# A change to a kernel

A Trainium2 kernel in raw Bass. Each change is traced through the code before it is run; then its result is given, and at the end why.

## The inputs

The reference program's inputs, by name, type and shape:

~~~text
L0_attn_x: float32 [8, 512, 512]
L0_attn_W: float32 [512, 512]
L0_attn_target_W: float32 [512, 512]
L0_attn_delta_W: float32 [512, 512]
L0_ffn_W_syn: float32 [2048, 512]
L0_ffn_b_syn: float32 [2048]
L0_ffn_W_out: float32 [512, 2048]
L0_ffn_b_out: float32 [512]
L0_ffn_gamma: float32 [512]
L0_ffn_beta: float32 [512]
~~~

## The kernel

This version passes the check below.

~~~python
import concourse.bass as bass
from concourse import mybir
from contextlib import ExitStack
FP32 = mybir.dt.float32
FP16 = mybir.dt.float16
I32 = mybir.dt.int32
ALU = mybir.AluOpType
ACT = mybir.ActivationFunctionType
AX = mybir.AxisListType.X
P = 128
TOK, D, N = 4096, 512, 2048
TILES = TOK // P
PAIRS = TILES // 2
KD = D // P
KN = N // P
QB = 4
HALF = N // 2
NZ = 256
BANK = 512
TOPK = max(1, int(N * (1.0 - 0.9)))
LN_EPS = 1e-5
H_LIMIT = 16384.0
X_SCALE = 512.0
U_SCALE = X_SCALE * X_SCALE
VAR_EPS = LN_EPS * X_SCALE * X_SCALE
ROUNDS = 5
SPREAD = 1.2965
MIDDLE = TOPK - 4.5
SIGN_MID = 2 * MIDDLE - N
SLOPE = 0.9 / (2 * N * 0.1755)
DAMP = 0.4
GATE = 8.5
T_MIN = 1e-18
LOWEST = -3.0e38
L_SEL, L_MM3, L_LN2, L_OUT = 4, 5, 6, 7
A_LN1, A_MM1 = 2, 3
FIRST, LAST = -A_MM1, TILES - 1 + L_OUT
ZS, XS, OS, CS = 6, 9, 3, ROUNDS
def live(t):
    return 0 <= t < TILES
def upto(t):
    return min(max(t + 1, 0), TILES)
def postln_kernel(nc, x, xT, wT, dwT, w_synT, b_syn, w_outT, b_out, gamma, beta, out):
    ctx = ExitStack()
    with ctx:
        def sb(name, shape, dt=FP32):
            return ctx.enter_context(nc.sbuf_tensor(name, shape, dt))
        def pb(name, shape, dt=FP32):
            return ctx.enter_context(nc.psum_tensor(name, shape, dt))
        def sem(name):
            return ctx.enter_context(nc.semaphore(name))
        def wait(eng, s, value):
            if value > 0:
                eng.wait_ge(s, value)
        t_syn = sb("t_syn", [P, KD, N], FP16)
        t_out = sb("t_out", [P, KN, D], FP16)
        weff = sb("weff", [P, KD, D])
        bias_z = sb("bias_z", [P, N])
        vecs = sb("vecs", [P, 3, D])
        bout_s, gamma_s, beta_s = vecs[:, 0, :], vecs[:, 1, :], vecs[:, 2, :]
        ones = sb("ones", [P, P])
        place = sb("place", [P, 8])
        cst = sb("cst", [P, 4])
        xT_sb = sb("xT_sb", [P, 2, KD, 2 * P])
        x1s = sb("x1s", [P, XS, D])
        x1b = sb("x1b", [P, 2, D])
        x1g = sb("x1g", [P, 2, D])
        xh = sb("xh", [P, 2, 2, D], FP16)
        xhT = sb("xhT", [P, 2, 2 * KD, P], FP16)
        z_sb = sb("z_sb", [P, ZS, N])
        w_sb = sb("w_sb", [P, N])
        hh = sb("hh", [P, 2, 2, N], FP16)
        hT = sb("hT", [P, 2, 2, KN, P], FP16)
        junk = sb("junk", [P, 2, N], FP16)
        junk_ln = sb("junk_ln", [P, 3, D], FP16)
        y_sb = sb("y_sb", [P, 2, D])
        sums = sb("sums", [P, 2, 2])
        nmean = sb("nmean", [P, 2, 2])
        ss = sb("ss", [P, 2, 3])
        var = sb("var", [P, 2, 3])
        rs = sb("rs", [P, 2, 3])
        b3 = sb("b3", [P, 2])
        t_col = sb("t_col", [P, CS])
        ng = sb("ng", [P, CS])
        dev = sb("dev", [P, 2, CS])
        signs = sb("signs", [P, CS])
        tmp = sb("tmp", [P, 8, CS])
        start = sb("start", [P, 4])
        m8 = sb("m8", [P, 2, 8])
        pick = sb("pick", [P, 2, 8])
        thr = sb("thr", [P, 2])
        hit = sb("hit", [P, 2])
        ok = sb("ok", [P, 2])
        flag = sb("flag", [1, 1], I32)
        psyn = sb("psyn", [P, KD])
        nsyn = sb("nsyn", [P, 1])
        pout = sb("pout", [P, KD])
        wsum = sb("wsum", [P, KD])
        wmean = sb("wmean", [P, KD])
        part = sb("part", [P, 3])
        part_out = sb("part_out", [P, 1])
        sc = sb("sc", [P, 20])
        b_in = sb("b_in", [P, KN])
        b_sq = sb("b_sq", [P, KN])
        z_ps = pb("z_ps", [P, 2, HALF])
        u_ps = pb("u_ps", [P, BANK])
        o_ps = [pb(f"o_ps{k}", [P, BANK]) for k in range(OS)]
        neg = hT[:, 0, 0, :, :].rearrange("p k t -> p (k t)")
        syn_in = [z_sb[:, k, :] for k in range(KD)]
        out_in = [z_sb[:, KD + k, :] for k in range(2)] + \
                 [hh[:, k, :, :].rearrange("p h n -> p (h n)").bitcast(FP32) for k in range(2)]
        dw_in = w_sb[:, :].rearrange("p (k n) -> p k n", k=KD)
        ident = y_sb[:, 0, 0:P]
        x_loaded = [sem(f"x_loaded{j}") for j in range(2)]
        weff_loaded = sem("weff_loaded")
        syn_loaded = [sem(f"syn_loaded{k}") for k in range(KD)]
        out_loaded = [sem(f"out_loaded{k}") for k in range(KD)]
        vec_loaded = sem("vec_loaded")
        bsyn_loaded = sem("bsyn_loaded")
        b_loaded = sem("b_loaded")
        stored = [sem(f"stored{j}") for j in range(2)]
        pool_setup = sem("pool_setup")
        consts_made = sem("consts_made")
        weff_made = sem("weff_made")
        vecs_made = sem("vecs_made")
        abs_summed = sem("abs_summed")
        nnz_summed = sem("nnz_summed")
        part_summed = sem("part_summed")
        sums_ready = sem("sums_ready")
        scaled = sem("scaled")
        t_syn_made = sem("t_syn_made")
        t_out_made = sem("t_out_made")
        setup_step = sem("setup_step")
        b_norm2 = sem("b_norm2")
        b_norm = sem("b_norm")
        sigma_var = sem("sigma_var")
        sigma_step = sem("sigma_step")
        u_ready = sem("u_ready")
        sq_done = [sem(f"sq_done{k}") for k in range(3)]
        neg_means = sem("neg_means")
        ln_var = sem("ln_var")
        rs_ready = sem("rs_ready")
        b3_ready = sem("b3_ready")
        x1_ready = sem("x1_ready")
        x_hi = sem("x_hi")
        x_lo = sem("x_lo")
        xT_done = [sem(f"xT_done{j}") for j in range(2)]
        z_ready = sem("z_ready")
        z_evac = sem("z_evac")
        t_reset = sem("t_reset")
        counted = sem("counted")
        update_step = sem("update_step")
        updated = sem("updated")
        masked = sem("masked")
        max8_done = sem("max8_done")
        thr_made = sem("thr_made")
        selected = sem("selected")
        flag_ready = sem("flag_ready")
        flag_read = sem("flag_read")
        h_made = sem("h_made")
        h_hi = sem("h_hi")
        h_lo = sem("h_lo")
        hiT = [sem(f"hiT{j}") for j in range(2)]
        loT = [sem(f"loT{j}") for j in range(2)]
        x1b_made = sem("x1b_made")
        x1g_made = sem("x1g_made")
        m3_done = sem("m3_done")
        r_made = sem("r_made")
        centred = sem("centred")
        v_made = sem("v_made")
        y_ready = sem("y_ready")
        def ln_no(s):
            return s + A_LN1 + 1
        def mean_no(s):
            return s - L_LN2 + 1
        def counts_to(s):
            return sum(upto(s - r) for r in range(ROUNDS))
        block = ctx.enter_context(nc.Block())
        @block.sync
        def _(sp):
            xT_v = xT.rearrange("(k p) t -> p k t", p=P)
            out_v = out.rearrange("(t p) d -> p t d", p=P)
            syn_v = w_synT.rearrange("(k p) n -> p k n", p=P)
            outw_v = w_outT.rearrange("(k p) d -> p k d", p=P)
            def load(pair):
                j = pair % 2
                wait(sp, u_ready, 2 * pair - 2)
                sp.dma_start(xT_sb[:, j, :, :], xT_v[:, :, pair * 2 * P:(pair + 1) * 2 * P]).then_inc(x_loaded[j], 16)
            sp.dma_start(weff[:, :, :], wT.rearrange("(k p) n -> p k n", p=P)).then_inc(weff_loaded, 16)
            sp.dma_start(dw_in, dwT.rearrange("(k p) n -> p k n", p=P)).then_inc(weff_loaded, 16)
            load(0)
            for k in range(KD):
                sp.dma_start(syn_in[k], syn_v[:, k, :]).then_inc(syn_loaded[k], 16)
            sp.dma_start(b_in[:, :], b_syn.rearrange("(p a) -> p a", p=P)).then_inc(b_loaded, 16)
            sp.dma_start(bias_z[:, :], b_syn.rearrange("(a n) -> a n", a=1).broadcast_to([P, N]))\
                .then_inc(bsyn_loaded, 16)
            load(1)
            for k in range(KD):
                dst = out_in[k].rearrange("p (c d) -> p c d", d=D)
                sp.dma_start(dst, outw_v[:, QB * k:QB * (k + 1), :]).then_inc(out_loaded[k], 16)
            for k, src in enumerate((b_out, gamma, beta)):
                sp.dma_start(vecs[:, k, :], src.rearrange("(a n) -> a n", a=1).broadcast_to([P, D])).then_inc(vec_loaded, 16)
            def transpose_x(t):
                j = t % 2
                sp.wait_ge(x_hi, t + 1)
                sp.wait_ge(x_lo, t + 1)
                wait(sp, z_ready, 2 * t - 2)
                sp.dma_start_transpose(out=xhT[:, j, :, :], in_=xh[:, j, :, :].rearrange("p h d -> p (h d)"))\
                    .then_inc(xT_done[j], 16)
            def transpose_hi(t):
                j = t % 2
                sp.wait_ge(h_hi, t + 1)
                wait(sp, m3_done, t - 1)
                sp.dma_start_transpose(out=hT[:, j, 0, :, :], in_=hh[:, j, 0, :]).then_inc(hiT[j], 16)
            def transpose_lo(t):
                j = t % 2
                sp.wait_ge(h_lo, t + 1)
                wait(sp, m3_done, t - 1)
                sp.dma_start_transpose(out=hT[:, j, 1, :, :], in_=hh[:, j, 1, :]).then_inc(loT[j], 16)
            def store(t):
                j = t % 2
                sp.wait_ge(y_ready, t + 1)
                sp.dma_start(out_v[:, t:t + 1, :], y_sb[:, j:j + 1, :]).then_inc(stored[j], 16)
            for s in range(FIRST, LAST + 1):
                if live(s - L_MM3):
                    transpose_lo(s - L_MM3)
                if s % 2 and 2 <= (s + 5) // 2 < PAIRS:
                    load((s + 5) // 2)
                if live(s + A_LN1):
                    transpose_x(s + A_LN1)
                if live(s - L_OUT):
                    store(s - L_OUT)
                if live(s - L_SEL):
                    transpose_hi(s - L_SEL)
            for j in range(2):
                sp.wait_ge(stored[j], 16 * (TILES // 2))
        @block.gpsimd
        def _(pool):
            g = nc.gpsimd
            made = 0
            for ap, value in ((ident, 0.0), (ones[:, :], 1.0), (cst[:, 0:3], -0.5), (cst[:, 3:4], 0.5),
                              (sums[:, :, :], 0.0), (ss[:, :, :], 0.0), (nmean[:, :, :], 0.0), (t_col[:, :], 0.0),
                              (ng[:, :], 0.0), (dev[:, :, :], 0.0), (signs[:, :], 0.0)):
                g.memset(ap, value).then_inc(pool_setup, 1)
                made += 1
            for k in range(8):
                g.memset(place[:, k:k + 1], float(N - 2 * (TOPK - 1 - k))).then_inc(pool_setup, 1)
                made += 1
            pool.wait_ge(pool_setup, made)
            g.affine_select(out=ident, in_=ident, compare_op=ALU.not_equal, fill=1.0, base=0,
                            pattern=[[-1, P]], channel_multiplier=1).then_inc(consts_made, 1)
            pool.wait_ge(consts_made, 1)
            def bias_norm():
                pool.wait_ge(b_norm2, 1)
                g.tensor_tensor(sc[:, 3:4], sc[:, 16:17], cst[:, 3:4], ALU.pow).then_inc(b_norm, 1)
            def scale_vecs():
                pool.wait_ge(vec_loaded, 48)
                g.tensor_scalar(vecs[:, :, :], vecs[:, :, :], X_SCALE, None, ALU.mult).then_inc(vecs_made, 1)
            def sigma():
                pool.wait_ge(sigma_var, 1)
                g.tensor_tensor(start[:, 0:1], sc[:, 14:15], cst[:, 3:4], ALU.pow).then_inc(sigma_step, 1)
                pool.wait_ge(sigma_step, 1)
                g.tensor_scalar(start[:, 1:2], start[:, 0:1], SPREAD, sc[:, 18:19], ALU.mult, ALU.add).then_inc(sigma_step, 1)
                g.tensor_scalar(start[:, 2:3], start[:, 0:1], -SLOPE, None, ALU.mult).then_inc(sigma_step, 1)
                pool.wait_ge(sigma_step, 3)
            def means(s):
                j, d, e = s % 2, s - L_LN2, s - L_OUT
                wait(pool, r_made, upto(d))
                wait(pool, v_made, upto(e))
                wait(pool, sq_done[1], upto(d - 2))
                wait(pool, sq_done[2], upto(e - 2))
                g.tensor_scalar(nmean[:, j, :], sums[:, j, :], -1.0 / D, None, ALU.mult).then_inc(neg_means, 1)
            def scales(s):
                j, a, d, e = s % 2, s + A_LN1, s - L_LN2, s - L_OUT
                wait(pool, sq_done[0], upto(a))
                wait(pool, sq_done[1], upto(d))
                wait(pool, sq_done[2], upto(e))
                g.tensor_scalar(var[:, j, :], ss[:, j, :], 1.0 / D, VAR_EPS, ALU.mult, ALU.add).then_inc(ln_var, 1)
                pool.wait_ge(ln_var, ln_no(s))
                g.tensor_tensor(rs[:, j, :], var[:, j, :], cst[:, 0:3], ALU.pow).then_inc(rs_ready, 1)
                if live(e):
                    pool.wait_ge(rs_ready, ln_no(s))
                    g.tensor_tensor(b3[:, j:j + 1], nmean[:, j, 1:2], rs[:, j, 2:3], ALU.mult).then_inc(b3_ready, 1)
            def add_bout(t):
                pool.wait_ge(x1_ready, t + 1)
                wait(pool, r_made, t - 1)
                g.tensor_tensor(x1b[:, t % 2, :], x1s[:, t % XS, :], bout_s, ALU.add).then_inc(x1b_made, 1)
            def add_beta(t):
                wait(pool, v_made, t - 1)
                g.tensor_tensor(x1g[:, t % 2, :], x1s[:, t % XS, :], beta_s, ALU.add).then_inc(x1g_made, 1)
            steps_made = [0]
            def step(ins):
                steps_made[0] += 1
                ins.then_inc(update_step, 1)
                return steps_made[0]
            def update(s):
                new, old = dev[:, s % 2, :], dev[:, (s + 1) % 2, :]
                q = [tmp[:, k, :] for k in range(8)]
                pool.wait_ge(counted, counts_to(s - 1))
                wait(pool, selected, upto(s - L_SEL - 1))
                made_dev = step(g.tensor_scalar(new, signs[:, :], SIGN_MID, None, ALU.add))
                pool.wait_ge(update_step, made_dev)
                crossed = step(g.tensor_tensor(q[0], new, old, ALU.mult))
                squared = step(g.tensor_tensor(q[1], new, new, ALU.mult))
                pool.wait_ge(update_step, crossed)
                damp = step(g.tensor_scalar(q[2], q[0], 0.0, -DAMP, ALU.is_lt, ALU.mult))
                pool.wait_ge(update_step, squared)
                far = step(g.tensor_scalar(q[3], q[1], GATE ** 2, None, ALU.is_gt))
                pool.wait_ge(update_step, damp)
                less = step(g.tensor_tensor(q[4], q[2], ng[:, :], ALU.mult))
                pool.wait_ge(update_step, far)
                moved = step(g.tensor_tensor(q[5], q[3], new, ALU.mult))
                pool.wait_ge(update_step, less)
                slope = step(g.tensor_tensor(ng[:, :], ng[:, :], q[4], ALU.add))
                pool.wait_ge(update_step, max(slope, moved))
                by = step(g.tensor_tensor(q[6], q[5], ng[:, :], ALU.mult))
                pool.wait_ge(update_step, by)
                at = step(g.tensor_tensor(q[7], t_col[:, :], q[6], ALU.add))
                pool.wait_ge(update_step, at)
                g.tensor_scalar(t_col[:, :], q[7], T_MIN, None, ALU.max).then_inc(updated, 1)
                pool.wait_ge(updated, s)
            def reset(t):
                c = t % CS
                step(g.tensor_copy(t_col[:, c:c + 1], start[:, 1:2]))
                step(g.tensor_copy(ng[:, c:c + 1], start[:, 2:3]))
                last = step(g.memset(dev[:, t % 2, c:c + 1], 0.0))
                pool.wait_ge(update_step, last)
            for s in range(FIRST, LAST + 1):
                if s == -1:
                    bias_norm()
                if s == 0:
                    sigma()
                if 1 <= s <= TILES + ROUNDS - 2:
                    update(s)
                if live(s):
                    reset(s)
                if live(s + A_LN1) or live(s - L_LN2) or live(s - L_OUT):
                    scales(s)
                l, d = s + 1 - L_MM3, s + 1 - L_LN2
                if s == 2:
                    scale_vecs()
                if live(s - L_SEL):
                    pool.wait_ge(h_made, s - L_SEL + 1)
                if live(l):
                    if l == 0:
                        pool.wait_ge(vecs_made, 1)
                    add_bout(l)
                if live(d):
                    add_beta(d)
                if live(d) or live(d - 1):
                    means(s + 1)
        @block.scalar
        def _(act):
            a_ = nc.scalar
            for k in range(KD):
                act.wait_ge(syn_loaded[k], 16)
                wait(act, abs_summed, k - 1)
                a_.activation(junk[:, k % 2, :], syn_in[k], ACT.Abs, accum_out=psyn[:, k:k + 1]).then_inc(abs_summed, 1)
            def sum_out(k):
                act.wait_ge(out_loaded[k], 16)
                act.wait_ge(nnz_summed, 1)
                act.wait_ge(abs_summed, KD + k - 1)
                a_.activation(junk[:, k % 2, :], out_in[k], ACT.Abs, accum_out=pout[:, k:k + 1]).then_inc(abs_summed, 1)
            def sum_nnz():
                act.wait_ge(t_syn_made, KD)
                act.wait_ge(abs_summed, KD)
                a_.activation(junk[:, 0, 0:KD * NZ].rearrange("p (k n) -> p k n", k=KD), t_syn[:, :, 0:NZ], ACT.Square,
                              accum_out=nsyn[:, :]).then_inc(nnz_summed, 1)
            def square1(s, t):
                act.wait_ge(u_ready, t + 1)
                wait(act, ln_var, ln_no(s - 2))
                wait(act, sq_done[0], t)
                a_.activation(junk_ln[:, 0, :], u_ps[:, :], ACT.Square, scale=1.0 / X_SCALE,
                              accum_out=ss[:, s % 2, 0:1]).then_inc(sq_done[0], 1)
            def square2(s, t):
                act.wait_ge(neg_means, mean_no(s))
                act.wait_ge(r_made, t + 1)
                wait(act, ln_var, ln_no(s - 2))
                wait(act, sq_done[1], t)
                a_.activation(junk_ln[:, 1, :], o_ps[t % OS][:, :], ACT.Square, bias=nmean[:, s % 2, 0:1],
                              accum_out=ss[:, s % 2, 1:2]).then_inc(sq_done[1], 1)
            def square3(s, t):
                act.wait_ge(neg_means, mean_no(s))
                act.wait_ge(v_made, t + 1)
                wait(act, ln_var, ln_no(s - 2))
                wait(act, sq_done[2], t)
                a_.activation(junk_ln[:, 2, :], o_ps[t % OS][:, :], ACT.Square, bias=nmean[:, s % 2, 1:2],
                              accum_out=ss[:, s % 2, 2:3]).then_inc(sq_done[2], 1)
            done = [0]
            def count(t, r):
                if r == 0:
                    act.wait_ge(z_evac, 2 * t + 2)
                    wait(act, updated, t)
                    bias = start[:, 1:2]
                else:
                    act.wait_ge(updated, t + r)
                    bias = t_col[:, t % CS:t % CS + 1]
                if t == 0 and r == 0:
                    act.wait_ge(sigma_step, 3)
                    act.wait_ge(abs_summed, 2 * KD)
                wait(act, counted, done[0] - 1)
                a_.activation(junk[:, done[0] % 2, :], z_sb[:, t % ZS, :], ACT.Sign, bias=bias,
                              scale=-1.0, accum_out=signs[:, t % CS:t % CS + 1]).then_inc(counted, 1)
                done[0] += 1
            def ln1_out(s, t):
                act.wait_ge(rs_ready, ln_no(s))
                wait(act, x1g_made, t - XS + 1)
                a_.activation(x1s[:, t % XS, :], u_ps[:, :], ACT.Copy, scale=rs[:, s % 2, 0:1]).then_inc(x1_ready, 1)
            def hi_x(t):
                act.wait_ge(x1_ready, t + 1)
                wait(act, xT_done[t % 2], 16 * (t // 2))
                a_.activation(xh[:, t % 2, 0, :], x1s[:, t % XS, :], ACT.Copy).then_inc(x_hi, 1)
            def ln3_out(s, t):
                act.wait_ge(b3_ready, t + 1)
                wait(act, stored[t % 2], 16 * (t // 2))
                a_.activation(y_sb[:, t % 2, :], o_ps[t % OS][:, :], ACT.Identity, bias=b3[:, s % 2:s % 2 + 1],
                              scale=rs[:, s % 2, 2:3]).then_inc(y_ready, 1)
            def hi_h(t):
                act.wait_ge(h_made, t + 1)
                wait(act, h_lo, t - 1)
                wait(act, hiT[t % 2], 16 * (t // 2))
                a_.activation(hh[:, t % 2, 0, :], z_sb[:, t % ZS, :], ACT.Copy).then_inc(h_hi, 1)
            for s in range(FIRST, LAST + 1):
                m, f, n = s, s - L_SEL, s + 1
                if live(f):
                    count(f, 4)
                if live(s - 3):
                    count(s - 3, 3)
                if live(s + A_LN1):
                    ln1_out(s, s + A_LN1)
                    hi_x(s + A_LN1)
                if live(s - L_OUT):
                    ln3_out(s, s - L_OUT)
                if live(s - 2):
                    count(s - 2, 2)
                if live(s - 1):
                    count(s - 1, 1)
                if live(f):
                    hi_h(f)
                if s == -1:
                    sum_nnz()
                if s in (-1, 0):
                    sum_out(2 * s + 2)
                    sum_out(2 * s + 3)
                if live(m):
                    count(m, 0)
                if live(n + A_LN1):
                    square1(n, n + A_LN1)
                if live(n - L_LN2):
                    square2(n, n - L_LN2)
                if live(n - L_OUT):
                    square3(n, n - L_OUT)
        @block.vector
        def _(dve):
            v = nc.vector
            nstep = [0]
            def link(ins):
                nstep[0] += 1
                ins.then_inc(setup_step, 1)
                dve.wait_ge(setup_step, nstep[0])
            def ternary(dst, src, hi, lo, done, k):
                wait(dve, done, k)
                part_neg = neg[:, 0:src.shape[-1]]
                link(v.tensor_scalar(part_neg, src, lo, None, ALU.is_lt))
                v.scalar_tensor_tensor(dst, src, hi, part_neg, ALU.is_gt, ALU.subtract).then_inc(done, 1)
            def first_weights():
                dve.wait_ge(weff_loaded, 32)
                link(v.tensor_tensor(weff[:, :, :], weff[:, :, :], dw_in, ALU.add))
                dve.wait_ge(consts_made, 1)
                for k in range(KD):
                    at = weff[:, k, k * P:(k + 1) * P]
                    v.tensor_tensor(at, at, ident, ALU.add).then_inc(setup_step, 1)
                nstep[0] += KD
                dve.wait_ge(setup_step, nstep[0])
                for k in range(KD):
                    v.tensor_scalar(weff[:, k, :], weff[:, k, :], U_SCALE, None, ALU.mult, ALU.add,
                                    accum_out=wsum[:, k:k + 1]).then_inc(setup_step, 1)
                nstep[0] += KD
                dve.wait_ge(setup_step, nstep[0])
                link(v.tensor_scalar(wmean[:, :], wsum[:, :], -1.0 / D, None, ALU.mult))
                for k in range(KD):
                    v.tensor_scalar(weff[:, k, :], weff[:, k, :], wmean[:, k:k + 1], None, ALU.add).then_inc(weff_made, 1)
            def first_sums():
                dve.wait_ge(b_loaded, 16)
                v.tensor_reduce(part[:, 1:2], b_in[:, :], AX, ALU.add).then_inc(setup_step, 1)
                nstep[0] += 1
                link(v.tensor_tensor(b_sq[:, :], b_in[:, :], b_in[:, :], ALU.mult))
                link(v.tensor_reduce(part[:, 2:3], b_sq[:, :], AX, ALU.add))
                dve.wait_ge(abs_summed, KD)
                v.tensor_reduce(part[:, 0:1], psyn[:, :], AX, ALU.add).then_inc(part_summed, 1)
                dve.wait_ge(sums_ready, 1)
                link(v.tensor_scalar(sc[:, 0:1], o_ps[0][:, 0:1], 1.0 / (N * D), None, ALU.mult))
                link(v.tensor_scalar(sc[:, 1:2], sc[:, 0:1], 1e-8, 0.5, ALU.add, ALU.mult))
                link(v.tensor_scalar(sc[:, 2:3], sc[:, 1:2], -1.0, None, ALU.mult))
                v.tensor_copy(sc[:, 16:17], o_ps[0][:, 2:3]).then_inc(b_norm2, 1)
                link(v.tensor_scalar(sc[:, 17:18], o_ps[0][:, 1:2], 1.0 / N, None, ALU.mult))
            def scaling():
                dve.wait_ge(b_norm, 1)
                link(v.scalar_tensor_tensor(sc[:, 4:5], sc[:, 0:1], float(D), sc[:, 3:4], ALU.mult, ALU.add))
                link(v.tensor_scalar(sc[:, 4:5], sc[:, 4:5], 1e-20, None, ALU.max))
                link(v.tensor_scalar(sc[:, 5:6].bitcast(I32), sc[:, 4:5].bitcast(I32), 0x7F800000, None,
                                     ALU.bitwise_and))
                link(v.reciprocal(sc[:, 6:7], sc[:, 5:6]))
                link(v.tensor_scalar(sc[:, 6:7], sc[:, 6:7], H_LIMIT, None, ALU.mult))
                link(v.tensor_scalar(sc[:, 7:8], sc[:, 0:1], sc[:, 6:7], 1.0 / X_SCALE, ALU.mult, ALU.mult))
                dve.wait_ge(bsyn_loaded, 16)
                link(v.tensor_scalar(bias_z[:, :], bias_z[:, :], sc[:, 6:7], None, ALU.mult))
            def spread():
                link(v.tensor_scalar(sc[:, 18:19], sc[:, 17:18], sc[:, 6:7], None, ALU.mult))
                link(v.tensor_scalar(sc[:, 12:13], sc[:, 16:17], sc[:, 6:7], 1.0 / N, ALU.mult, ALU.mult))
                link(v.tensor_scalar(sc[:, 13:14], sc[:, 18:19], sc[:, 18:19], None, ALU.mult))
                link(v.scalar_tensor_tensor(sc[:, 12:13], sc[:, 12:13], sc[:, 6:7], sc[:, 13:14], ALU.mult, ALU.subtract))
                link(v.tensor_scalar(sc[:, 12:13], sc[:, 12:13], 0.0, None, ALU.max))
                link(v.tensor_scalar(sc[:, 13:14], sc[:, 7:8], sc[:, 7:8], X_SCALE * X_SCALE / NZ, ALU.mult, ALU.mult))
                dve.wait_ge(sums_ready, 2)
                v.scalar_tensor_tensor(sc[:, 14:15], o_ps[1][:, 0:1], sc[:, 13:14], sc[:, 12:13], ALU.mult, ALU.add)\
                    .then_inc(sigma_var, 1)
            def out_part():
                dve.wait_ge(abs_summed, 2 * KD)
                v.tensor_reduce(part_out[:, :], pout[:, :], AX, ALU.add).then_inc(part_summed, 1)
            def out_scale():
                dve.wait_ge(sums_ready, 3)
                link(v.tensor_scalar(sc[:, 8:9], o_ps[2][:, 0:1], 1.0 / (N * D), None, ALU.mult))
                link(v.tensor_scalar(sc[:, 9:10], sc[:, 8:9], 1e-8, 0.5, ALU.add, ALU.mult))
                link(v.tensor_scalar(sc[:, 10:11], sc[:, 9:10], -1.0, None, ALU.mult))
                link(v.tensor_scalar(sc[:, 11:12], sc[:, 5:6], sc[:, 8:9], X_SCALE / H_LIMIT, ALU.mult, ALU.mult))
            def out_weights(k):
                ternary(t_out[:, QB * k:QB * (k + 1), :].rearrange("p c d -> p (c d)"), out_in[k],
                        sc[:, 9:10], sc[:, 10:11], t_out_made, k)
            def lo_h(t):
                j = t % 2
                dve.wait_ge(h_hi, t + 1)
                wait(dve, loT[j], 16 * (t // 2))
                v.tensor_tensor(hh[:, j, 1, :], z_sb[:, t % ZS, :], hh[:, j, 0, :], ALU.subtract).then_inc(h_lo, 1)
            def below(t):
                dve.wait_ge(updated, t + ROUNDS - 1)
                wait(dve, max8_done, t)
                z = z_sb[:, t % ZS, :]
                v.scalar_tensor_tensor(w_sb[:, :], z, t_col[:, t % CS:t % CS + 1], z, ALU.is_le, ALU.mult)\
                    .then_inc(masked, 1)
            def top8(t):
                dve.wait_ge(masked, t + 1)
                v.max(out=m8[:, t % 2, :], in_=w_sb[:, :]).then_inc(max8_done, 1)
            def select(t):
                j, c = t % 2, t % CS
                dve.wait_ge(max8_done, t + 1)
                dve.wait_ge(counted, counts_to(t + L_SEL - 1) + 1)
                v.tensor_scalar(pick[:, j, :], place[:, :], signs[:, c:c + 1], None, ALU.is_equal, ALU.add,
                                accum_out=hit[:, j:j + 1]).then_inc(thr_made, 1)
                dve.wait_ge(thr_made, 2 * t + 1)
                v.scalar_tensor_tensor(ok[:, j:j + 1], m8[:, j, 0:1], t_col[:, c:c + 1], hit[:, j:j + 1],
                                       ALU.is_lt, ALU.mult).then_inc(selected, 1)
                v.scalar_tensor_tensor(pick[:, j, :], place[:, :], signs[:, c:c + 1], m8[:, j, :],
                                       ALU.is_equal, ALU.mult, accum_out=thr[:, j:j + 1]).then_inc(thr_made, 1)
            def evac(t, c):
                dve.wait_ge(z_ready, 2 * t + c + 1)
                if c == 0:
                    wait(dve, h_lo, t - ZS + 1)
                v.scalar_tensor_tensor(z_sb[:, t % ZS, c * HALF:(c + 1) * HALF], z_ps[:, c, :], sc[:, 7:8],
                                       bias_z[:, c * HALF:(c + 1) * HALF], ALU.mult, ALU.add).then_inc(z_evac, 1)
            def lo_x(t):
                j = t % 2
                dve.wait_ge(x_hi, t + 1)
                wait(dve, xT_done[j], 16 * (t // 2))
                v.tensor_tensor(xh[:, j, 1, :], x1s[:, t % XS, :], xh[:, j, 0, :], ALU.subtract).then_inc(x_lo, 1)
            def general(t):
                j = t % 2
                dve.wait_ge(flag_ready, t + 1)
                v.tensor_copy(flag[:, :], z_ps[0:1, 0, 0:1]).then_inc(flag_read, 1)
                dve.wait_ge(flag_read, t + 1)
                good = dve.value_load(flag[0:1, 0:1], min_val=0, max_val=P)
                with dve.If(good != P):
                    v.tensor_copy(w_sb[:, :], z_sb[:, t % ZS, :])
                    dve.drain()
                    full, last = divmod(TOPK - 1, 8)
                    with dve.Fori(0, full):
                        v.max(out=m8[:, j, :], in_=w_sb[:, :])
                        dve.drain()
                        v.match_replace(out=w_sb[:, :], in_to_replace=m8[:, j, :], in_values=w_sb[:, :],
                                        imm_value=LOWEST)
                        dve.drain()
                    v.max(out=m8[:, j, :], in_=w_sb[:, :])
                    dve.drain()
                    v.tensor_scalar(thr[:, j:j + 1], m8[:, j, last:last + 1], 0.0, None, ALU.max)
                    dve.drain()
            def hidden(t):
                dve.wait_ge(thr_made, 2 * t + 2)
                z = z_sb[:, t % ZS, :]
                v.scalar_tensor_tensor(z, z, thr[:, t % 2:t % 2 + 1], z, ALU.is_ge, ALU.mult).then_inc(h_made, 1)
            def centre(s, t):
                dve.wait_ge(rs_ready, ln_no(s))
                v.scalar_tensor_tensor(o_ps[t % OS][:, :], o_ps[t % OS][:, :], nmean[:, s % 2, 0:1], gamma_s,
                                       ALU.add, ALU.mult).then_inc(centred, 1)
            def add_v(s, t):
                dve.wait_ge(centred, t + 1)
                dve.wait_ge(x1g_made, t + 1)
                wait(dve, neg_means, mean_no(s - 1))
                v.scalar_tensor_tensor(o_ps[t % OS][:, :], o_ps[t % OS][:, :], rs[:, s % 2, 1:2], x1g[:, t % 2, :],
                                       ALU.mult, ALU.add, accum_out=sums[:, (s + 1) % 2, 1:2]).then_inc(v_made, 1)
            def add_r(s, t):
                dve.wait_ge(m3_done, t + 1)
                dve.wait_ge(x1b_made, t + 1)
                wait(dve, neg_means, mean_no(s - 1))
                v.scalar_tensor_tensor(o_ps[t % OS][:, :], o_ps[t % OS][:, :], sc[:, 11:12], x1b[:, t % 2, :],
                                       ALU.mult, ALU.add, accum_out=sums[:, (s + 1) % 2, 0:1]).then_inc(r_made, 1)
            first_weights()
            first_sums()
            for c in range(2):
                for k in range(KD):
                    ternary(t_syn[:, k, c * HALF:(c + 1) * HALF], syn_in[k][:, c * HALF:(c + 1) * HALF],
                            sc[:, 1:2], sc[:, 2:3], t_syn_made, c * KD + k)
                lo_x(c)
            scaling()
            for s in range(FIRST, LAST + 1):
                m, f, l, d = s, s - L_SEL, s - L_MM3, s - L_LN2
                if live(l):
                    lo_h(l)
                if live(m):
                    evac(m, 0)
                    evac(m, 1)
                if s == 0:
                    spread()
                    out_part()
                if live(f):
                    below(f)
                    top8(f)
                    select(f)
                if live(s + A_LN1) and s >= 0:
                    lo_x(s + A_LN1)
                if s == 1:
                    out_scale()
                    out_weights(0)
                    out_weights(1)
                if s in (2, 3):
                    out_weights(s)
                if live(f):
                    general(f)
                    hidden(f)
                if live(d):
                    centre(s, d)
                    add_v(s, d)
                if live(l):
                    add_r(s, l)
        @block.tensor
        def _(pe):
            mm = nc.tensor.matmul
            def mm1(t):
                j = (t // 2) % 2
                pe.wait_ge(x_loaded[j], 16 * (t // 4 + 1))
                wait(pe, x1_ready, t)
                for k in range(KD):
                    last = mm(u_ps[:, :], xT_sb[:, j, k, (t % 2) * P:(t % 2 + 1) * P], weff[:, k, :],
                              start=k == 0, stop=k == KD - 1)
                last.then_inc(u_ready, 1)
            def mm2(t, c):
                j = t % 2
                if c == 0:
                    pe.wait_ge(xT_done[j], 16 * (t // 2 + 1))
                    wait(pe, flag_read, t - L_SEL)
                wait(pe, z_evac, 2 * t + c - 1)
                for k in range(KD):
                    for h in range(2):
                        for b in range(HALF // BANK):
                            n0 = c * HALF + b * BANK
                            last = mm(z_ps[:, c, b * BANK:(b + 1) * BANK], xhT[:, j, h * KD + k, :],
                                      t_syn[:, k, n0:n0 + BANK], start=k == 0 and h == 0,
                                      stop=k == KD - 1 and h == 1)
                last.then_inc(z_ready, 1)
            def mm3_hi(t):
                j = t % 2
                pe.wait_ge(hiT[j], 16 * (t // 2 + 1))
                wait(pe, y_ready, t - OS + 1)
                for c in range(KN):
                    mm(o_ps[t % OS][:, :], hT[:, j, 0, c, :], t_out[:, c, :], start=c == 0, stop=False)
            def mm3_lo(t):
                j = t % 2
                pe.wait_ge(loT[j], 16 * (t // 2 + 1))
                for c in range(KN):
                    last = mm(o_ps[t % OS][:, :], hT[:, j, 1, c, :], t_out[:, c, :], start=False, stop=c == KN - 1)
                last.then_inc(m3_done, 1)
            def flags(s, t):
                pe.wait_ge(selected, t + 1)
                pe.wait_ge(z_evac, 2 * upto(s))
                wait(pe, flag_read, t)
                mm(z_ps[0:1, 0, 0:1], ones[:, 0:1], ok[:, t % 2:t % 2 + 1], start=True, stop=True).then_inc(flag_ready, 1)
            def total(dst, src, made, count):
                pe.wait_ge(made, count)
                mm(dst, ones[:, :], src, start=True, stop=True).then_inc(sums_ready, 1)
            pe.wait_ge(consts_made, 1)
            pe.wait_ge(weff_made, KD)
            for s in range(FIRST, LAST + 1):
                f, l, n = s - L_SEL, s - L_MM3, s + 1
                if live(l):
                    if l == 0:
                        pe.wait_ge(t_out_made, KD)
                    mm3_hi(l)
                    mm3_lo(l)
                if live(f):
                    flags(s, f)
                if live(s + A_MM1):
                    mm1(s + A_MM1)
                if live(n):
                    if n == 0:
                        pe.wait_ge(t_syn_made, KD)
                    mm2(n, 0)
                    if n == 0:
                        pe.wait_ge(t_syn_made, 2 * KD)
                    mm2(n, 1)
                if s == FIRST:
                    total(o_ps[0][:, 0:3], part[:, :], part_summed, 1)
                if n == 0:
                    total(o_ps[1][:, 0:1], nsyn[:, :], nnz_summed, 1)
                if n == 1:
                    total(o_ps[2][:, 0:1], part_out[:, :], part_summed, 2)
_INS = ["x", "xT", "wT", "dwT", "w_synT", "b_syn", "w_outT", "b_out", "gamma", "beta"]
def kernel(L0_attn_x, L0_attn_W, L0_attn_target_W, L0_attn_delta_W, L0_ffn_W_syn, L0_ffn_b_syn, L0_ffn_W_out,
           L0_ffn_b_out, L0_ffn_gamma, L0_ffn_beta):
    import numpy as np
    import concourse.bacc as bacc
    from concourse.bass_utils import run_bass_kernel_spmd
    x = np.asarray(L0_attn_x)
    shape = x.shape
    x = x.reshape(TOK, D)
    host = {"x": x, "xT": x.T, "wT": np.asarray(L0_attn_W).T, "dwT": np.asarray(L0_attn_delta_W).T,
            "w_synT": np.asarray(L0_ffn_W_syn).T, "b_syn": np.asarray(L0_ffn_b_syn),
            "w_outT": np.asarray(L0_ffn_W_out).T, "b_out": np.asarray(L0_ffn_b_out),
            "gamma": np.asarray(L0_ffn_gamma), "beta": np.asarray(L0_ffn_beta)}
    nc = bacc.Bacc("TRN2", target_bir_lowering=False, num_devices=1)
    arrays, args = {}, []
    for name in _INS:
        a = np.ascontiguousarray(host[name])
        arrays[f"in_{name}"] = a
        args.append(nc.dram_tensor(f"in_{name}", a.shape, mybir.dt.from_np(a.dtype), kind="ExternalInput").ap())
    args.append(nc.dram_tensor("out_y", (TOK, D), FP32, kind="ExternalOutput").ap())
    postln_kernel(nc, *args)
    r = run_bass_kernel_spmd(nc, [arrays], core_ids=[0])
    return r.results[0]["out_y"].reshape(shape)
~~~

## The check

Each version is built for the chip and then run in the instruction-level simulator with its race detector on. The run must end, and the outputs must be finite and agree with the reference within bounds. A version can fail by a data race, a semaphore race, a deadlock, NaN or inf, wrong values, a read of memory that it has not written, or a refusal by the build. The simulator fills memory that was never written with NaN and refuses most reads of bytes that still belong to an earlier tile.

## Change 1, to the kernel above

~~~diff
--- before.py
+++ after.py
@@ -330,12 +330,16 @@
                     bias_norm()
                 if s == 0:
                     sigma()
-                if 1 <= s <= TILES + ROUNDS - 2:
+                if 1 <= s < TILES:
                     update(s)
                 if live(s):
                     reset(s)
+                if TILES < s + 1 <= TILES + ROUNDS - 2:
+                    update(s + 1)
                 if live(s + A_LN1) or live(s - L_LN2) or live(s - L_OUT):
                     scales(s)
+                if s + 1 == TILES:
+                    update(s + 1)
                 l, d = s + 1 - L_MM3, s + 1 - L_LN2
                 if s == 2:
                     scale_vecs()
@@ -420,6 +424,13 @@
                 wait(act, h_lo, t - 1)
                 wait(act, hiT[t % 2], 16 * (t // 2))
                 a_.activation(hh[:, t % 2, 0, :], z_sb[:, t % ZS, :], ACT.Copy).then_inc(h_hi, 1)
+            def squares(s):
+                if live(s + A_LN1):
+                    square1(s, s + A_LN1)
+                if live(s - L_LN2):
+                    square2(s, s - L_LN2)
+                if live(s - L_OUT):
+                    square3(s, s - L_OUT)
             for s in range(FIRST, LAST + 1):
                 m, f, n = s, s - L_SEL, s + 1
                 if live(f):
@@ -429,12 +440,16 @@
                 if live(s + A_LN1):
                     ln1_out(s, s + A_LN1)
                     hi_x(s + A_LN1)
-                if live(s - L_OUT):
+                if live(s - L_OUT) and s < TILES:
                     ln3_out(s, s - L_OUT)
                 if live(s - 2):
                     count(s - 2, 2)
                 if live(s - 1):
                     count(s - 1, 1)
+                if s >= TILES:
+                    squares(s)
+                    if live(s - L_OUT):
+                        ln3_out(s, s - L_OUT)
                 if live(f):
                     hi_h(f)
                 if s == -1:
@@ -444,12 +459,8 @@
                     sum_out(2 * s + 3)
                 if live(m):
                     count(m, 0)
-                if live(n + A_LN1):
-                    square1(n, n + A_LN1)
-                if live(n - L_LN2):
-                    square2(n, n - L_LN2)
-                if live(n - L_OUT):
-                    square3(n, n - L_OUT)
+                if n < TILES:
+                    squares(n)
         @block.vector
         def _(dve):
             v = nc.vector
@@ -611,7 +622,7 @@
                             sc[:, 1:2], sc[:, 2:3], t_syn_made, c * KD + k)
                 lo_x(c)
             scaling()
-            for s in range(FIRST, LAST + 1):
+            for s in range(FIRST, TILES):
                 m, f, l, d = s, s - L_SEL, s - L_MM3, s - L_LN2
                 if live(l):
                     lo_h(l)
@@ -641,6 +652,22 @@
                     add_v(s, d)
                 if live(l):
                     add_r(s, l)
+            for s in range(TILES, LAST + 1):
+                f, l, d = s - L_SEL, s - L_MM3, s - L_LN2
+                if live(f):
+                    below(f)
+                if live(l):
+                    lo_h(l)
+                if live(f):
+                    top8(f)
+                    select(f)
+                    general(f)
+                    hidden(f)
+                if live(d):
+                    centre(s, d)
+                    add_v(s, d)
+                if live(l):
+                    add_r(s, l)
         @block.tensor
         def _(pe):
             mm = nc.tensor.matmul
@@ -690,12 +717,14 @@
             pe.wait_ge(weff_made, KD)
             for s in range(FIRST, LAST + 1):
                 f, l, n = s - L_SEL, s - L_MM3, s + 1
+                if live(f) and s >= TILES:
+                    flags(s, f)
                 if live(l):
                     if l == 0:
                         pe.wait_ge(t_out_made, KD)
                     mm3_hi(l)
                     mm3_lo(l)
-                if live(f):
+                if live(f) and s < TILES:
                     flags(s, f)
                 if live(s + A_MM1):
                     mm1(s + A_MM1)
~~~

### Trace

1. The hunks, in order.
 - Pool: `update(s)` is now issued at step s only for 1..31. Update 32 moves to step 31 after `scales(31)`. Updates 33..35 move to steps 32..34 ahead of `scales`. Touches `t_col`, `ng`, `dev`, `tmp`, `counted`, `selected`, `updated`.
 - ACT: a helper `squares(s)` wraps square1/2/3 (`ss`, `junk_ln`, `o_ps`, `sq_done`).
 - ACT: from s=32, `squares(s)` runs inside step s after the counts, followed by `ln3_out`. Below that, `ln3_out` stays in place.
 - ACT: the end of step s calls `squares(n)` only for n<32.
 - DVE: the main loop stops at 31. A tail loop covers 32..38 with `below` ahead of `lo_h`, and without evac and `lo_x`.
 - PE: from s=32, `flags` goes before mm3.

2. Is every call still made once and in order? With TILES=32, `1 <= s < TILES` gives updates 1..31. `s + 1 == TILES` gives 32 at s=31. `TILES < s + 1 <= 35` gives 33, 34, 35 at s=32, 33, 34. That is 35 updates in order, so `pool.wait_ge(updated, s)` counts correctly. Squares run for n=-2..31 at step n-1, then for 32..38 at step n. The old n=39 had only dead tiles (39-7=32), so the set is unchanged.

3. What does the DVE tail omit? `evac(m)` is live to s=31 and `lo_x(s + A_LN1)` to s=29. The setup pieces run at s≤3. Nothing live is lost, and neither is any wait that a removed call carried.

4. Pool step 31 by hand: update(31), reset(31), scales(31), update(32), `h_made` ≥28, add_bout(27), add_beta(26), means(32). Update(32) waits `counted` ≥ counts_to(31) = 32+31+30+29+28 = 150 and `selected` ≥ upto(27)=28. The last of those counts is `count(31, 0)` at the end of ACT step 31. It sits behind ln3_out(31,24), which needs b3 from scales(31), already issued; it also sits behind hi_h(27), which needs `h_made` 28 from DVE step 31. That hidden(27) needs flags(31,27), count(27,4) and update 31. None of these needs update 32 or means(32), so there is no cycle.

5. Does update(32) overtake reset(31)? Reset ends with `pool.wait_ge(update_step, last)`, so the column writes of `t_col`, `ng` and `dev[:, 1, 1:2]` have completed. The `signs` that it reads are covered by 150 counts, count(31,0) included.

6. Pool step 32 has update(33) before scales(32). counts_to(32) = 32+32+31+30+29 = 154. ACT step 32 brings counts (28,4), (29,3), (30,2), (31,1), that is 151..154, each needing `updated` 32 from pool step 31. All four precede `squares(32)` and `ln3_out(32, 25)` in the ACT stream. Had ln3_out kept its old position, it would have waited on b3 from scales(32) behind update(33); the condition `and s < TILES` on the old call removes that cycle.

7. Update(33) also wants `selected` ≥29, meaning select(28) in DVE step 32. In the tail, below(28) takes `updated` 32, lo_h(27) takes `h_hi` 28 from ACT step 31, top8 takes `masked` 29, and select takes counts_to(31)+1 = 151. All of these come before `centre(32, 26)`, which waits for scales(32). The chain runs forward only.

8. scales(32) wants `sq_done[1]` 27 and `sq_done[2]` 26. square2(32,26) waits `neg_means` ≥27, which means(32) at pool step 31 supplies, and `r_made` 27 from add_r(31,26). square3 wants `v_made` 26 from add_v(31,25). Each is issued earlier without needing scales(32).

9. Steps 33 to 35. counts_to(33)=157 and counts_to(34)=159; ACT supplies three counts at step 33 and two at step 34. Update(34) wants select(29) and update(35) wants select(30), each in its own DVE step. count(31,4) and below(31) at step 35 want `updated` 35, issued at pool step 34. select(31) wants 160, which count(31,4) gives.

10. Can an earlier update overwrite `t_col` under a reader? The readers on other engines are ACT counts and DVE below/select. The unchanged `pool.wait_ge(counted, counts_to(s - 1))` and `wait(pool, selected, upto(s - L_SEL - 1))` cover them. The last thr operation of select reads `signs` and `m8`, and not `t_col`; general reads no `t_col` either. New counts of round r≥1 wait for `updated` before they rewrite `signs`. This is an ordering by semaphore, independent of which step issues the update.

11. PE step 32: `flags(32, 28)` waits `selected` 29, `z_evac` 64 and `flag_read` 28, then mm3(27). Does select(28) need mm3(27)? DVE step 31 ends with add_r(31,26), which needs m3_done 27 from PE step 31; mm3(27) feeds only add_r(32,27), after select. The flag matmul writes a `z_ps` bank that DVE last read in evac (64) or general(27) (`flag_read` 28). The Trainium skill on PSUM makes two engines in one bank and quadrant at once an error; these waits keep them apart.

12. `o_ps` banks at step 32: mm3(27) writes slot 0, last used by tile 24, and waits `y_ready` ≥25. square2(26) reads slot 2, and centre(26) follows through sq_done, scales and `rs_ready`. square3(25) reads slot 1 after `v_made` 26. PE's mm3(28) on slot 1 waits `y_ready` 26, raised by ln3_out(25), which now follows square3 on ACT. No new bank overlap appears.

13. Small slots with moved readers. `ss[:, j]`: square2(32) waits `ln_var` ≥ ln_no(30)=33, raised by the instruction that reads it. `rs[:, 0]` rewritten by scales(32): ln3_out(30) and ln3_out(31) precede squares(32) on ACT, whose queue is strict FIFO, and means(32) already required `v_made` 26, past add_v(30,24). `nmean`: means(34) rewrites slot 0 and waits `sq_done[1]` ≥27 and `sq_done[2]` ≥26, which are the squares(32) themselves. `sums`: add_r(33) waits mean_no(32).

14. DVE swap: below(28) writes `w_sb` after `max8_done` 28 and after general(27) on the same engine, whose branch drains. lo_h touches `hh` and `z_sb` of tile 27, disjoint from `w_sb`. lo_h still waits `h_hi` 28 and `loT[1]` 16*13; hi_h(29) waits `h_lo` 28.

15. SP step 32: transpose_lo(27) needs `h_lo` 28, store(25) needs `y_ready` 26, transpose_hi(28) needs `h_hi` 29. ACT issues ln3_out(25) then hi_h(28), matching that order. mm3_lo(27) needs only the first. All transposes stay on the one SP stream.

16. End: scales(38) wants `sq_done[2]` 32 from square3(38,31), whose `neg_means` 33 is means(38) at pool step 37. ln3_out(38,31) and store(31) follow. Operands are the same instructions as before, so no new legality question arises.

17. Weighing: the riskiest move is update(33..35) ahead of scales, which could deadlock with ACT. It is closed by all counts of a tail step preceding `squares(s)` and `ln3_out`, and by select preceding `centre`. No fault was found; the forecast is a pass.

Verdict before the run: it passes the check (chance of passing: 95 in 100).

### Result

The version passed the check. It also gave the right result on a Trainium2 chip.

## Why change 1 passed

A near version deadlocked:

~~~text
DeadlockException: Deadlock detected!
simulate(): machine quiescent with 6 timeline(s) still parked — deadlock:
  Core 0: PL waits for ACT, ACT waits for PL.
  The program has branches, so an instruction said to be still to come may never run.
  Core 0: PL is stuck at I-1861 (EventSemaphore, just before kernel.py:301): counted (Sem148) is 147 and must be >= 150. ACT I-3323 (Activation, kernel.py:404) would add 1, but comes 3 instructions after I-3319, where ACT is stuck; 12 more instructions would add to it.
[cut]
~~~

From that version to this one:

~~~diff
--- before.py
+++ after.py
@@ -335,8 +335,10 @@
                 if live(s):
                     reset(s)
-                if TILES <= s + 1 <= TILES + ROUNDS - 2:
+                if TILES < s + 1 <= TILES + ROUNDS - 2:
                     update(s + 1)
                 if live(s + A_LN1) or live(s - L_LN2) or live(s - L_OUT):
                     scales(s)
+                if s + 1 == TILES:
+                    update(s + 1)
                 l, d = s + 1 - L_MM3, s + 1 - L_LN2
                 if s == 2:
~~~

The weak spot is step 31, the last step in which ACT keeps the old order. There `ln3_out(31, 24)` stands after counts (27, 4) and (28, 3) but before (29, 2), (30, 1) and (31, 0). It waits `act.wait_ge(b3_ready, t + 1)`, and b3 comes from `scales(31)`. Update(32) needs `counted` ≥ counts_to(31) = 32+31+30+29+28 = 150.

`if s + 1 == TILES:` puts update(32) after `scales(31)`, so b3 is issued first and ACT reaches the missing counts.

The near version had `TILES <= s + 1`, which issued update(32) before `scales(31)`. The total was then counts_to(30) = 145 plus two, which is the message's 147 of 150. Pool parked at `counted`; ACT parked at I-3319, likely the b3 wait of ln3_out, with a count three instructions later. Each waited for the other.

`TILES < s + 1` may keep updates 33 to 35 early, because from step 32 the counts precede `squares(s)` and ln3_out. The deciding rule comes from the code: an engine takes its stream in order, so a wait must not stand ahead of the increment that the other engine needs when only work behind that engine's own wait can meet it. The message confirms the cycle.

The trace in hindsight. The forecast was right. Step 4 decided it: it placed count(31,0) behind ln3_out(31,24) and noted that scales(31) was "already issued" ahead of update(32), which is exactly the order that the near version reversed. Step 6 found the matching cycle for step 32 and the ACT reordering that avoids it. Recounted, 150, 154, 157, 159 and 160 hold, as do the thresholds for `neg_means`, `sq_done` and `selected`. Step 17 ranked updates 33 to 35 as the riskiest move; the demonstrated failure lay at update 32, which step 4 had closed. The pass settles the doubts on deadlock and on the reused slots in the simulator, and the chip run gave the right result.

To carry over. When an in-order engine's wait is moved earlier to shorten a pipeline tail, check at the step where old and new orders meet that every increment it needs lies ahead, on the other engine, of anything waiting for work now issued after the moved wait.
